# A change to a kernel

A Trainium2 kernel in raw Bass. Each change is traced through the code before it is run; then its result is given, and at the end why.

## The inputs

From the reference program:

~~~python
kernel_name = 'mk_cond_seq_d1_seqx_r2_4a9d24'
_drawn_inputs = setup_inputs
def setup_inputs(seed: int=0):
    np.random.seed(seed)
    _w = jnp.asarray
    def _rec_inputs():
        import jax
        import jax.numpy as jnp
        _rk = jax.random.key(seed)
        x = 7.22e-05 + 1 * jax.random.normal(jax.random.fold_in(_rk, 1), (2, 2048, 512), jnp.float32)
        _lenS = 2048 - jax.random.randint(jax.random.fold_in(_rk, 7), (2,), 0, max(1, 2048 // 4) + 1, jnp.int32)
        _lenS2 = 2048 - jax.random.randint(jax.random.fold_in(_rk, 8), (2,), 0, max(1, 2048 // 4) + 1, jnp.int32)
        cond_1024 = 0.0061147 + 1.02565 * jax.random.normal(jax.random.fold_in(_rk, 11), (2, 512), jnp.float32)
        return (x, cond_1024)
    x, cond_1024 = _rec_inputs()
    def _L0_cond_setup():
        import jax, jax.numpy as jnp
        import numpy as np
        B, L, D, NH, MLP = (4, 1024, 512, 16, 2048)
        KD = D // NH
        EPS = 1e-05
        def layer_norm(x, scale=None):
            mu = jnp.mean(x, axis=-1, keepdims=True)
            var = jnp.var(x, axis=-1, keepdims=True)
            y = (x - mu) * jax.lax.rsqrt(var + EPS)
            return y * scale if scale is not None else y
        def rotary_pos_emb(x):
            dim, seq = (x.shape[-1], x.shape[-2])
            inv_freqs = 10000.0 ** (-jnp.arange(0, dim, 2, dtype=jnp.float32) / dim)
            grid = jnp.arange(seq, dtype=jnp.float32)[:, None] * inv_freqs[None, :]
            sin = jnp.repeat(jnp.sin(grid), 2, axis=-1)
            cos = jnp.repeat(jnp.cos(grid), 2, axis=-1)
            x1, x2 = (x[..., ::2], x[..., 1::2])
            xs = jnp.stack([-x2, x1], axis=-1).reshape(x.shape)
            return x * cos + xs * sin
        key = jax.random.key(seed)
        ks = jax.random.split(key, 11)
        def lin(k, fan_in, fan_out):
            return jax.random.normal(k, (fan_in, fan_out), jnp.float32) / np.sqrt(fan_in)
        return {'x': jax.random.normal(ks[0], (B, L, D), jnp.float32), 't_emb': jax.random.normal(ks[1], (B, 1, D), jnp.float32), 'w_scale': lin(ks[2], D, D), 'w_offset': lin(ks[3], D, D), 'wq': lin(ks[4], D, D), 'wk': lin(ks[5], D, D), 'wv': lin(ks[6], D, D), 'wo': lin(ks[7], D, D), 'mlp_ln_scale': jnp.ones((D,), jnp.float32), 'w1': lin(ks[8], D, MLP), 'w2': lin(ks[9], MLP, D)}
    _L0_cond_all = _L0_cond_setup()
    _L0_cond_in = {k: v for k, v in _L0_cond_all.items() if k in ('w_scale', 'w_offset', 'wq', 'wk', 'wv', 'wo', 'mlp_ln_scale', 'w1', 'w2')}
    del _L0_cond_all
    return {'x': x, 'cond_1024': cond_1024, 'L0_cond_w_scale': _L0_cond_in['w_scale'], 'L0_cond_w_offset': _L0_cond_in['w_offset'], 'L0_cond_wq': _L0_cond_in['wq'], 'L0_cond_wk': _L0_cond_in['wk'], 'L0_cond_wv': _L0_cond_in['wv'], 'L0_cond_wo': _L0_cond_in['wo'], 'L0_cond_mlp_ln_scale': _L0_cond_in['mlp_ln_scale'], 'L0_cond_w1': _L0_cond_in['w1'], 'L0_cond_w2': _L0_cond_in['w2']}
def setup_inputs(seed=0):
    import zlib
    import numpy as np
    out = dict(_drawn_inputs(seed))
    spreads = {'L0_cond_mlp_ln_scale': (1.0, 0.2)}
    factors = {'L0_cond_w_scale': 2.711, 'L0_cond_wq': 4.07, 'L0_cond_wk': 4.092}
    for name, (base, spread) in spreads.items():
        noise = np.random.default_rng([zlib.crc32(name.encode()), seed]).standard_normal(out[name].shape)
        drawn = base * np.exp(spread * noise) if base else spread * noise
        out[name] = jnp.asarray(drawn.astype(out[name].dtype))
    for name, factor in factors.items():
        out[name] = (out[name] * factor).astype(out[name].dtype)
    return out
~~~

## The kernel

This version passes the check below. Parts that the changes do not touch are left out, as marked.

~~~python
from contextlib import ExitStack
import numpy as np
import concourse.bass as bass
from concourse import mybir
F32 = mybir.dt.float32
F32R = mybir.dt.float32r
ALU = mybir.AluOpType
ACT = mybir.ActivationFunctionType
AX = mybir.AxisListType
P = 128
BATCH, SEQ, D, HEADS, MLP = 2, 2048, 512, 16, 2048
KD = D // HEADS
EPS = 1e-5
T = BATCH * SEQ
CH = 512
NCHUNK = T // CH
TT = CH // P
CT = D // P
FT = MLP // P
G = P // KD
JT = SEQ // P
IC = SEQ // CH
NATT = BATCH * CT * IC
HI, LO = 0, 1
# ... lines 25 to 30 left out
def qkv_stage(nc, x, cond, w_scale, w_offset, wq, wk, wv, cos, sin, ident, qk_d, v_d):
    ctx = ExitStack()
    with ctx:
        def sb(name, shape, dt=F32):
            return ctx.enter_context(nc.sbuf_tensor("a_" + name, shape, dt))
        def sem(name):
            return ctx.enter_context(nc.semaphore("a_" + name))
        XR = 2
        RR = 2
        SR = 4
        TILES = 2 * CT
        BANKS = TILES + TT
        PR = 4
# ... lines 44 to 65 left out
        proj = ctx.enter_context(nc.psum_tensor("a_proj", [P, PR, CH], F32))
        turned = ctx.enter_context(nc.psum_tensor("a_turned", [P, CT, CH], F32))
# ... lines 68 to 94 left out
        with nc.Block() as block:
            @block.sync
            def _(sp):
                for s in (*rot_stored, *v_stored):
                    sp.sem_inc(s, 16)
                sp.dma_start(cond_t[:], cond).then_inc(consts_in, 16)
                sp.dma_start(id_t[:], ident).then_inc(consts_in, 16)
                def load_w(n):
                    sp.dma_start(w_in[:, n % 2], weights[n].rearrange("(k p) d -> p k d", p=P)).then_inc(w_in_loaded[n % 2], 16)
                def load_x(c, par):
                    sp.wait_ge(xn_done, (TT + 1) * c)
                    sp.dma_start(x_in[:, par], x_v[c]).then_inc(x_loaded[par], 16)
                load_w(0)
                load_w(1)
                sp.dma_start(x_in[:, 0], x_v[0]).then_inc(x_loaded[0], 16)
                sp.dma_start(cos_t[:], cos).then_inc(consts_in, 16)
                sp.dma_start(sin_t[:], sin).then_inc(consts_in, 16)
                sp.wait_ge(mod_mm, 1)
                load_w(2)
                sp.wait_ge(mod_mm, 2)
                load_w(3)
                sp.wait_ge(w_lo, CT)
                load_w(4)
                def chunk(c, par, i, last):
                    if not last:
                        load_x(c + 1, 1 - par)
                    n0 = (c // IC) * (CT * IC) + c % IC
                    for m in range(TILES):
                        sp.wait_ge(rot_lo, TILES * c + m + 1 + RR)
                        s = m % SR
                        sp.dma_start(qk_d[m // CT][n0 + (m % CT) * IC].rearrange("s p t -> p s t"),
                                     rot_s[:, s].bitcast(F32)).then_inc(rot_stored[s], 16)
                    for a in range(TT):
                        sp.wait_ge(proj_out, BANKS * c + TILES + a + 1 + PR)
                        sp.dma_start(v_d[TT * c + a], v_out[:, a % 2]).then_inc(v_stored[a % 2], 16)
                chunks_in_pairs(sp, NCHUNK // 2, chunk)
                for s in rot_stored:
                    sp.wait_ge(s, 16 * NCHUNK * TILES // SR + 16)
                for s in v_stored:
                    sp.wait_ge(s, 16 * NCHUNK * TT // 2 + 16)
            @block.scalar
            def _(act):
                act.sem_inc(proj_out, PR)
                act.wait_ge(mod_mm, 2)
                act.activation(mod[:].rearrange("p w k b -> p (w k b)"), turned[:, 0, 0:2 * CT * BATCH], ACT.Copy).then_inc(mod_done, 1)
                act.wait_ge(mod_done, 1)
                def norm_std(c):
                    act.wait_ge(stats_done, TT * (c + 1))
                    act.activation(std[:], mv[:, :, 1], ACT.Sqrt, bias=eps[:, 0:1]).then_inc(std_done, 1)
                def modulate(c, b):
                    for k in range(CT):
                        act.wait_ge(turned_done, CT * c + k + 1)
                        act.wait_ge(h_split, CT * c + k + 1)
                        act.activation(h_full[:, k % 2], turned[:, k], ACT.Identity, bias=mod[:, 1, k, bass.ds(b, 1)],
                                       scale=mod[:, 0, k, bass.ds(b, 1)]).then_inc(h_full_done, 1)
                def split_w(n):
                    act.wait_ge(w_in_loaded[n % 2], 16 * (n // 2 + 1))
                    for k in range(CT):
                        act.activation(w[:, n - 2, HI, k], w_in[:, n % 2, k], ACT.Copy).then_inc(w_hi, 1)
                norm_std(0)
                modulate(0, 0)
                for n in (2, 3, 4):
                    split_w(n)
                def chunk(c, par, i, last):
                    if not last:
                        norm_std(c + 1)
                    for m in range(TILES):
                        act.wait_ge(proj_done, BANKS * c + m + 1)
                        act.wait_ge(swapped, TILES * c + m + 1)
                        act.wait_ge(cos_done, TILES * c + m + 1)
                        act.activation(raw[:, m % RR], proj[:, m % PR], ACT.Copy,
                                       scale=float(D) ** -0.5 if m < CT else 1.0).then_inc(proj_out, 1)
                        if m:
                            high(c, m - 1)
                    high(c, TILES - 1)
                    if not last:
                        modulate(c + 1, (i + par) // 2)
                    for a in range(TT):
                        act.wait_ge(proj_done, BANKS * c + TILES + a + 1)
                        act.wait_ge(v_stored[a % 2], 16 * (TT // 2 * c + a // 2) + 16)
                        act.activation(v_out[:, a % 2], proj[:, (TILES + a) % PR], ACT.Copy).then_inc(proj_out, 1)
                def high(c, m):
                    s = m % SR
                    act.wait_ge(rot_done, TILES * c + m + 1 + RR)
                    act.wait_ge(rot_stored[s], 16 * (TILES // SR * c + m // SR) + 16)
                    act.activation(rot_s[:, s, HI], rot[:, m % RR], ACT.Copy).then_inc(rot_hi, 1)
                chunks_in_pairs(act, NCHUNK // 2, chunk)
            @block.vector
            def _(dve):
# ... lines 184 to 188 left out
                def norm(c, par):
# ... lines 190 to 196 left out
                    dve.wait_ge(std_done, c + 1)
                    nc.vector.reciprocal(rstd[:], std[:]).then_inc(xn_done, 1)
                    dve.wait_ge(xn_done, (TT + 1) * c + TT + 2)
                    for a in range(TT):
                        nc.vector.tensor_scalar(xn[:, a], x_in[:, par, a], mv[:, a, 0:1], rstd[:, a:a + 1],
                                                ALU.subtract, ALU.mult).then_inc(xn_done, 1)
                def split_h(c, par):
                    for k in range(CT):
# ... lines 205 to 217 left out
                def chunk(c, par, i, last):
                    if not last:
                        norm(c + 1, 1 - par)
                    at = (c % IC) * CH
                    for m in range(TILES):
                        k = TILES * c + m
                        s = m % RR
                        dve.wait_ge(proj_out, BANKS * c + m + 1 + PR)
                        dve.wait_ge(rot_done, k + 1)
                        dve.nop(nofuse=True)
                        nc.vector.stream_shuffle(swap[:, s], raw[:, s], [lane ^ 1 for lane in range(KD)]).then_inc(swapped, 1)
                        dve.wait_ge(swapped, k + 1 + RR)
                        nc.vector.tensor_tensor(swap[:, s], swap[:, s], sin_t[:, bass.ds(at, CH)], ALU.mult).then_inc(sin_done, 1)
                        dve.wait_ge(sin_done, k + 1)
                        dve.wait_ge(cos_done, k + 1 + RR)
                        dve.wait_ge(rot_lo, k + 1)
                        nc.vector.tensor_tensor(rot[:, s], swap[:, s], by_cos[:, s], ALU.add).then_inc(rot_done, 1)
                    if not last:
                        split_h(c + 1, 1 - par)
                chunks_in_pairs(dve, NCHUNK // 2, chunk)
            @block.gpsimd
            def _(pool):
                pool.sem_inc(cos_done, RR)
                pool.sem_inc(rot_lo, RR)
                pool.wait_ge(consts_in, 64)
                def low(c, m):
                    pool.wait_ge(rot_hi, TILES * c + m + 1)
                    s = m % SR
                    nc.gpsimd.tensor_tensor(rot_s[:, s, LO], rot[:, m % RR], rot_s[:, s, HI].bitcast(F32),
                                            ALU.subtract).then_inc(rot_lo, 1)
                def chunk(c, par, i, last):
                    at = (c % IC) * CH
                    for m in range(TILES):
                        pool.wait_ge(proj_out, BANKS * c + m + 1 + PR)
                        pool.wait_ge(rot_done, TILES * c + m + 1)
                        pool.nop(nofuse=True)
                        nc.gpsimd.tensor_tensor(by_cos[:, m % RR], raw[:, m % RR], cos_t[:, bass.ds(at, CH)],
                                                ALU.mult).then_inc(cos_done, 1)
                        if m:
                            low(c, m - 1)
                    low(c, TILES - 1)
                chunks_in_pairs(pool, NCHUNK // 2, chunk)
            @block.tensor
            def _(pe):
# ... lines 262 to 278 left out
                def chunk(c, par, i, last):
                    pe.wait_ge(h_split, CT * (c + 1) + 2)
                    for m in range(TILES):
                        wi = m // CT
                        pe.wait_ge(w_lo, CT * (wi + 1))
                        pe.wait_ge(proj_out, BANKS * c + m + 1)
                        cols = bass.ds((m % CT) * P, P)
                        for k in range(CT):
                            for n, (x1, x2) in enumerate(((HI, HI), (HI, LO), (LO, HI))):
                                mm = pe.matmul(proj[:, m % PR], w[:, wi, x1, k, cols], h[:, par, x2, k],
                                               start=k == 0 and n == 0, stop=k == CT - 1 and n == 2)
                        mm.then_inc(proj_done, 1)
                    if not last:
                        turn(c + 1)
                    pe.wait_ge(w_lo, 3 * CT)
                    for a in range(TT):
                        pe.wait_ge(proj_out, BANKS * c + TILES + a + 1)
                        rows = bass.ds(a * P, P)
                        for k in range(CT):
                            for n, (x1, x2) in enumerate(((HI, HI), (HI, LO), (LO, HI))):
                                mm = pe.matmul(proj[:, (TILES + a) % PR], h[:, par, x1, k, rows], w[:, 2, x2, k],
                                               start=k == 0 and n == 0, stop=k == CT - 1 and n == 2)
                        mm.then_inc(proj_done, 1)
                chunks_in_pairs(pe, NCHUNK // 2, chunk)
def attention_stage(nc, qk_d, v_d, ident, y_d):
    ctx = ExitStack()
    with ctx:
        def sb(name, shape, dt=F32):
            return ctx.enter_context(nc.sbuf_tensor("b_" + name, shape, dt))
        def sem(name):
            return ctx.enter_context(nc.semaphore("b_" + name))
        ROWS = 3 * KD
        UNITS = G * TT
        AHEAD = 4
        ER = 4
        TURN_AT = 13
        OUT_AT = 2
        POOL_TILES = (0, 1, 3, 6, 7, 9, 10, 12, 13)
        DVE_TILES = (2, 4)
        PE_TILES = tuple(t for t in range(JT) if t not in POOL_TILES + DVE_TILES)
        POOL_ADDS, DVE_ADDS = len(POOL_TILES) - 1, len(DVE_TILES) - 1
        SLOTS = G * JT + 2
        HALF = SEQ // 2
        k_main = sb("k_main", [ROWS + 2, G, SEQ], F32R)
        k_max = sb("k_max", [ROWS, G, SEQ], F32R)
        q_max = sb("q_max", [ROWS, G, CH], F32R)
        q_main = sb("q_main", [ROWS + 2, 2, G, CH], F32R)
        v_t = sb("v_t", [P, JT, P])
        weight = sb("weight", [P, ER, G, CH])
        sum_pool = sb("sum_pool", [P, 2, G, CH])
        sum_dve = sb("sum_dve", [P, G, CH])
        ones = sb("ones", [P, KD])
        id_t = sb("id_t", [P, P])
        half_max = sb("half_max", [P, UNITS, 2])
        top = sb("top", [P, UNITS])
        top_s = sb("top_s", [P, 2, UNITS], F32R)
        top_row = sb("top_row", [UNITS, 2, P])
        y_raw = sb("y_raw", [P, CH])
        inverse = sb("inverse", [P, CH])
        y_out = sb("y_out", [P, 2, CH])
        logits = ctx.enter_context(nc.psum_tensor("b_logits", [P, 2, CH], F32))
        wide = ctx.enter_context(nc.psum_tensor("b_wide", [P, 2, HALF], F32))
        y_ps = ctx.enter_context(nc.psum_tensor("b_y_ps", [P, CH], F32))
        sum_ps = ctx.enter_context(nc.psum_tensor("b_sum_ps", [P, CH], F32))
        id_in = sem("id_in")
        consts = sem("consts")
        q_main_in = [sem(f"q_main_in{i}") for i in range(2)]
        q_max_in = [sem(f"q_max_in{g}") for g in range(G)]
        k_max_in = [sem(f"k_max_in{g}") for g in range(G)]
        kv_in = [sem(f"kv_in{j}") for j in range(IC)]
        top_in = [sem(f"top_in{i}") for i in range(2)]
        main_done = sem("main_done")
        exp_done = sem("exp_done")
        wide_done = sem("wide_done")
        wide_read = sem("wide_read")
        top_done = sem("top_done")
        y_steps = sem("y_steps")
        pool_sum = sem("pool_sum")
        dve_sum = sem("dve_sum")
        sum_done = sem("sum_done")
        y_copied = sem("y_copied")
        inv_done = sem("inv_done")
        y_done = sem("y_done")
        y_stored = [sem(f"y_stored{i}") for i in range(2)]
        def slot(n, s, g):
            last = isinstance(n, int) and n == NATT - 1
            return 2 + SLOTS * n + G * s + g + (2 if s > TURN_AT and not last else 0)
        def turn_slot(n, part):
            return 2 + SLOTS * n + G * (TURN_AT + 1) + part
        def adds_of(tiles, t):
            return max(tiles.index(t), 1)
        def has_unit(s, left):
            return left > (1 if s + AHEAD >= UNITS else 0)
        def chunks(eng, chunk):
            chunk(0, 0, 0, NATT - 1)
            chunk(1, 1, 0, NATT - 2)
            with eng.Fori(1, NATT // 2 - 1) as i:
                chunk(2 * i, 0, i, NATT)
                chunk(2 * i + 1, 1, i, NATT)
            chunk(NATT - 2, 0, NATT // 2 - 1, 1)
            chunk(NATT - 1, 1, NATT // 2 - 1, 0)
        def stack(name, n):
            for r, part in enumerate((HI, HI, LO) if name == "q" else (HI, LO, HI)):
                src = qk_d[0 if name == "q" else 1][n][part]
                yield slice(r * KD, (r + 1) * KD), src.rearrange("(g d) t -> d g t", d=KD)
        with nc.Block() as block:
            @block.sync
            def _(sp):
                for s in y_stored:
                    sp.sem_inc(s, 16)
                sp.dma_start(id_t[:], ident).then_inc(id_in, 16)
                def load_q_max(n, g):
                    for rows, src in stack("q", n):
                        sp.dma_start(q_max[rows, g].bitcast(F32), src[:, g]).then_inc(q_max_in[g], 16)
                def load_k_max(quad, g):
                    for r, part in enumerate((HI, LO, HI)):
                        src = qk_d[1][bass.ds(IC * quad, IC), part, g * KD:(g + 1) * KD, :].rearrange("j d t -> d j t")
                        sp.dma_start(k_max[r * KD:(r + 1) * KD, g].bitcast(F32).rearrange("d (j t) -> d j t", t=CH),
                                     src).then_inc(k_max_in[g], 16)
                def load_q_main(n, par):
# ... lines 399 to 409 left out
                def store_y(quad, ic, par):
                    sp.dma_start(y_d[(quad // CT) * (IC * CT) + ic * CT + quad % CT], y_out[:, par]).then_inc(y_stored[par], 16)
                for g in range(G):
                    load_k_max(0, g)
# ... lines 414 to 417 left out
                for g in range(G):
                    sp.wait_ge(wide_done, 2 * TT * (g + 1))
                    load_q_max(1, g)
                sp.wait_ge(exp_done, 4)
                load_top(0)
                def chunk(n, ic, left):
                    par = ic % 2
                    quad = n // IC
                    if left:
                        sp.wait_ge(main_done, 2 + SLOTS * n)
                        load_q_main(n + 1, 1 - par)
                    for g in range(G):
                        if left > 1:
                            sp.wait_ge(wide_done, 2 * (UNITS * (n + 1) + TT * (g + 1)))
                            load_q_max(n + 2, g)
                            if ic == IC - 2:
                                load_k_max(quad + 1, g)
                        if g == 1 and not (isinstance(n, int) and n == 0):
                            sp.wait_ge(y_done, n + 1)
                            store_y(quad if ic else quad - 1, (ic - 1) % IC, 1 - par)
                        if g and left and ic == IC - 1:
                            sp.wait_ge(y_steps, JT * n + TT * g + ER)
                            load_kv(quad + 1, g - 1)
                    if left:
                        sp.wait_ge(exp_done, turn_slot(n, 1) + 3)
                        load_top(1 - par)
                        if ic == IC - 1:
                            sp.wait_ge(y_steps, JT * (n + 1) + ER)
                            load_kv(quad + 1, IC - 1)
                for ic in range(IC):
                    chunk(ic, ic, NATT)
                with sp.Fori(1, NATT // IC - 1) as quad:
                    for ic in range(IC):
                        chunk(IC * quad + ic, ic, NATT)
                for ic in range(IC):
                    chunk(NATT - IC + ic, ic, IC - 1 - ic)
                sp.wait_ge(y_done, NATT + 1)
                store_y(NATT // IC - 1, IC - 1, 1)
                for s in y_stored:
                    sp.wait_ge(s, 16 * NATT // 2 + 16)
            @block.scalar
            def _(act):
                act.sem_inc(exp_done, 2)
                act.sem_inc(y_copied, 1)
                def turned(k, part):
                    act.wait_ge(main_done, k + 1)
                    act.activation(top_row[:, part], logits[0:UNITS, k % 2 if isinstance(k, int) else part, 0:P],
                                   ACT.Copy).then_inc(exp_done, 1)
                def copy_y(n):
                    act.wait_ge(y_steps, JT * (n + 1) + ER)
                    act.wait_ge(y_done, n + 1)
                    act.activation(y_raw[:], y_ps[:], ACT.Copy).then_inc(y_copied, 1)
                for part in (HI, LO):
                    turned(part, part)
                def chunk(n, par, i, left):
                    for s in range(JT):
                        act.wait_ge(y_steps, JT * n + s + 1)
                        old, when = (s - ER) % JT, n - (s < ER)
                        if old in POOL_TILES:
                            act.wait_ge(pool_sum, POOL_ADDS * when + adds_of(POOL_TILES, old) + POOL_ADDS)
                        if old in DVE_TILES:
                            act.wait_ge(dve_sum, DVE_ADDS * when + adds_of(DVE_TILES, old) + DVE_ADDS)
                        for g in range(G):
                            act.wait_ge(main_done, slot(n, s, g) + 1)
                            act.activation(weight[:, s % ER, g], logits[:, g % 2], ACT.Exp).then_inc(exp_done, 1)
                        if s == 0 and not (isinstance(n, int) and n == 0):
                            copy_y(n - 1)
                        if s == TURN_AT and left:
                            for part in (HI, LO):
                                act.wait_ge(main_done, turn_slot(n, part) + 1)
                                act.activation(top_row[:, part], logits[0:UNITS, part, 0:P], ACT.Copy).then_inc(exp_done, 1)
                chunks(act, chunk)
                copy_y(NATT - 1)
            @block.vector
            def _(dve):
                dve.sem_inc(wide_read, 2)
                dve.sem_inc(y_done, 1)
                dve.sem_inc(dve_sum, DVE_ADDS)
                nc.vector.memset(ones[:], 1.0).then_inc(consts, 1)
                nc.vector.memset(k_main[ROWS:ROWS + 2].bitcast(F32), -1.0).then_inc(consts, 1)
                def maximum(k, u):
                    for half in range(2):
                        dve.wait_ge(wide_done, k + half + 1)
                        nc.vector.reduce_max(half_max[:, u, half:half + 1], wide[:, half], AX.X).then_inc(wide_read, 1)
                def tops(n):
                    dve.wait_ge(wide_read, 2 * UNITS * (n + 1) + 2)
                    nc.vector.tensor_tensor(top[:], half_max[:, :, 0], half_max[:, :, 1], ALU.max).then_inc(top_done, 1)
                    dve.wait_ge(top_done, 3 * n + 1)
                    nc.vector.tensor_copy(top_s[:, HI], top[:]).then_inc(top_done, 1)
                    dve.wait_ge(top_done, 3 * n + 2)
                    nc.vector.tensor_tensor(top_s[:, LO], top[:], top_s[:, HI].bitcast(F32), ALU.subtract).then_inc(top_done, 1)
                def finish(n, par, i):
                    dve.wait_ge(sum_done, n + 3)
                    dve.wait_ge(y_copied, n + 2)
                    dve.wait_ge(y_stored[par], 16 * i + 16)
                    nc.vector.reciprocal(inverse[:], sum_ps[:]).then_inc(inv_done, 1)
                    dve.wait_ge(inv_done, n + 1)
                    nc.vector.tensor_tensor(y_out[:, par], y_raw[:], inverse[:], ALU.mult).then_inc(y_done, 1)
                for u in range(UNITS + AHEAD):
                    if u == UNITS:
                        tops(0)
                    maximum(2 * u, u % UNITS)
                def chunk(n, par, i, left):
                    for s in range(JT):
                        if has_unit(s, left):
                            maximum(2 * (UNITS * (n + 1) + s + AHEAD), (s + AHEAD) % UNITS)
                        if left and s + AHEAD == UNITS - 1:
                            tops(n + 1)
                        if s == OUT_AT and not (isinstance(n, int) and n == 0):
                            finish(n - 1, 1 - par, i - 1 + par)
                        t = s - 1
                        if t in DVE_TILES[1:]:
                            k = DVE_TILES.index(t)
                            dve.wait_ge(exp_done, slot(n, t, G - 1) + 3)
                            if k == 1:
                                dve.wait_ge(sum_done, n + 2)
                            else:
                                dve.wait_ge(dve_sum, DVE_ADDS * n + k - 1 + DVE_ADDS)
                            first = weight[:, DVE_TILES[0] % ER] if k == 1 else sum_dve[:]
                            nc.vector.tensor_tensor(sum_dve[:], first, weight[:, t % ER], ALU.add).then_inc(dve_sum, 1)
                chunks(dve, chunk)
                finish(NATT - 1, 1, NATT // 2 - 1)
            @block.gpsimd
            def _(pool):
                pool.sem_inc(pool_sum, POOL_ADDS)
                def chunk(n, par, i, left):
                    for k, t in enumerate(POOL_TILES[1:], 1):
                        pool.wait_ge(exp_done, slot(n, t, G - 1) + 3)
                        if k == 1:
                            pool.wait_ge(sum_done, n + 1)
                        else:
                            pool.wait_ge(pool_sum, POOL_ADDS * n + k - 1 + POOL_ADDS)
                        first = weight[:, POOL_TILES[0] % ER] if k == 1 else sum_pool[:, par]
                        nc.gpsimd.tensor_tensor(sum_pool[:, par], first, weight[:, t % ER], ALU.add).then_inc(pool_sum, 1)
                chunks(pool, chunk)
            @block.tensor
            def _(pe):
                pe.sem_inc(y_steps, ER)
                pe.sem_inc(sum_done, 2)
                pe.wait_ge(consts, 2)
                pe.wait_ge(id_in, 16)
                def max_part(k, n, u, half, part):
                    g, a = u // TT, u % TT
                    if a == 0 and half == part == 0:
                        pe.wait_ge(q_max_in[g], 48 * (n + 1))
                        pe.wait_ge(k_max_in[g], 48 * (n // IC + 1))
                    if part == 0:
                        pe.wait_ge(wide_read, k + 1)
                    at = half * HALF + part * CH
                    mm = pe.matmul(wide[:, half, part * CH:(part + 1) * CH], q_max[:, g, a * P:(a + 1) * P],
                                   k_max[:, g, at:at + CH], start=True, stop=True)
                    if part:
                        mm.then_inc(wide_done, 1)
                def turn(k, n, part):
                    if part == 0:
                        pe.wait_ge(top_done, 3 * (n + 1))
                    pe.wait_ge(exp_done, k + 1)
                    pe.transpose(logits[0:UNITS, part, 0:P], top_s[:, part].bitcast(F32), id_t[:]).then_inc(main_done, 1)
                def main(n, par, s, g):
                    pe.wait_ge(exp_done, slot(n, s, g) + 1)
                    pe.matmul(logits[:, g % 2], k_main[:, g, s * P:(s + 1) * P], q_main[:, par, g],
                              start=True, stop=True).then_inc(main_done, 1)
                def with_v(n, s):
                    pe.wait_ge(exp_done, slot(n, s, G - 1) + 3)
                    if s == 0:
                        pe.wait_ge(y_copied, n + 1)
                    for g in range(G):
                        head = slice(g * KD, (g + 1) * KD)
                        mm = pe.matmul(y_ps[head], v_t[:, s, head], weight[:, s % ER, g], start=s == 0, stop=s == JT - 1)
                    if s in PE_TILES:
                        if s == PE_TILES[0]:
                            pe.wait_ge(y_done, n + 1)
                        for g in range(G):
                            mm = pe.matmul(sum_ps[g * KD:(g + 1) * KD], ones[:], weight[:, s % ER, g],
                                           start=s == PE_TILES[0], stop=False)
                    mm.then_inc(y_steps, 1)
                def sums(n, par):
                    pe.wait_ge(pool_sum, POOL_ADDS * (n + 1) + POOL_ADDS)
                    pe.wait_ge(dve_sum, DVE_ADDS * (n + 1) + DVE_ADDS)
                    for part, last in ((sum_pool[:, par], False), (sum_dve[:], True)):
                        for g in range(G):
                            mm = pe.matmul(sum_ps[g * KD:(g + 1) * KD], ones[:], part[:, g],
                                           start=False, stop=last)
                    mm.then_inc(sum_done, 1)
                for u in range(UNITS + AHEAD):
                    if u == UNITS + 2:
                        for part in (HI, LO):
                            turn(part, 0, part)
                    for half in range(2):
                        for part in range(2):
                            max_part(2 * u + half, u // UNITS, u % UNITS, half, part)
                def chunk(n, par, i, left):
                    pe.wait_ge(q_main_in[par], 48 * (i + 1))
                    pe.wait_ge(top_in[par], 32 * (i + 1))
                    for s in range(JT):
                        if s % TT == 0:
                            pe.wait_ge(kv_in[s // TT], 64 * (n // IC + 1))
                        if has_unit(s, left):
                            u = s + AHEAD
                            k = 2 * (UNITS * (n + 1) + u)
                            unit = (n + 1 + u // UNITS, u % UNITS)
                            main(n, par, s, 0)
                            max_part(k, *unit, 0, 0)
                            max_part(k, *unit, 0, 1)
                            main(n, par, s, 1)
                            max_part(k + 1, *unit, 1, 0)
                            main(n, par, s, 2)
                            max_part(k + 1, *unit, 1, 1)
                            main(n, par, s, 3)
                        else:
                            for g in range(G):
                                main(n, par, s, g)
                        if s:
                            with_v(n, s - 1)
                        if s == OUT_AT and not (isinstance(n, int) and n == 0):
                            sums(n - 1, 1 - par)
                        if s == TURN_AT and left:
                            for part in (HI, LO):
                                turn(turn_slot(n, part), n + 1, part)
                    with_v(n, JT - 1)
                chunks(pe, chunk)
                sums(NATT - 1, 1)
def mlp_stage(nc, x, y_d, wo, ln_scale, w1, w2, ident, out):
    ctx = ExitStack()
    with ctx:
        def sb(name, shape, dt=F32):
            return ctx.enter_context(nc.sbuf_tensor("c_" + name, shape, dt))
        def sem(name):
            return ctx.enter_context(nc.semaphore("c_" + name))
        SPLIT_AT = {2: 0, 4: 1, 6: 2, 8: 3}
        WO_AT = {4: 0, 6: 1, 8: 2, 10: 3}
        ADD_AT = {5: 0, 7: 1, 9: 2, 11: 3}
        NORM_AT = 12
        PIECES = CT + CT * CT + FT
        GROUP = CT + FT // CT
# ... lines 653 to 668 left out
        up_ps = ctx.enter_context(nc.psum_tensor("c_up_ps", [P, 2, CH], F32))
        aux_ps = ctx.enter_context(nc.psum_tensor("c_aux_ps", [P, 2, CH], F32))
        out_ps = ctx.enter_context(nc.psum_tensor("c_out_ps", [P, TT, D], F32))
# ... lines 672 to 707 left out
        def chunks(eng, chunk):
            chunk(0, 0)
            with eng.Fori(0, NCHUNK // 2 - 1) as i:
                chunk(2 * i + 1, 1)
                chunk(2 * i + 2, 0)
            chunk(NCHUNK - 1, 1)
# ... lines 714 to 717 left out
        with nc.Block() as block:
            @block.sync
            def _(sp):
                for s in stored:
                    sp.sem_inc(s, 16)
                sp.dma_start(id_t[:], ident).then_inc(consts_in, 16)
                sp.dma_start(scale[:], ln_scale).then_inc(consts_in, 16)
                def load_piece(k):
                    if k >= TT:
                        sp.wait_ge(piece_lo, k - TT + 1)
                    sp.dma_start(x1[:, 1, k % TT], pieces[k][0]).then_inc(piece_in[k % TT], 16)
                def load_y(c):
                    for a in range(TT):
                        sp.dma_start(xn[:, a].rearrange("p (q t) -> p q t", q=CT),
                                     y_v[c][:, :, a * P:(a + 1) * P]).then_inc(y_in[a], 16)
                def store(c, par):
                    sp.wait_ge(out_done, TT * (c + 1) + TT)
                    sp.dma_start(out_v[c], x1[:, par]).then_inc(stored[par], 16)
                for k in range(CT):
                    load_piece(k)
                load_y(0)
                sp.dma_start(x1[:, 0], x_v[0]).then_inc(x_in[0], 16)
                for k in group(0):
                    load_piece(k)
                def chunk(c, par):
                    if not is_first(c):
                        store(c - 1, 1 - par)
                    if not is_last(c):
                        sp.wait_ge(turned, CT * (c + 1))
                        load_y(c + 1)
                        if is_first(c):
                            for k in range(CT + GROUP, PIECES):
                                load_piece(k)
                            sp.wait_ge(piece_lo, PIECES)
                        sp.wait_ge(stored[1 - par], 16 * ((c + 1) // 2) + 16)
                        sp.dma_start(x1[:, 1 - par], x_v[c + 1]).then_inc(x_in[1 - par], 16)
                chunks(sp, chunk)
                store(NCHUNK - 1, 1)
                for s in stored:
                    sp.wait_ge(s, 16 * NCHUNK // 2 + 16)
            @block.scalar
            def _(act):
                act.sem_inc(gelu_done, 2)
                act.wait_ge(consts_in, 32)
                act.wait_ge(eps_set, 1)
                def piece_high(k):
                    act.wait_ge(piece_in[k % TT], 16 * (k // TT + 1))
                    act.activation(pieces[k][1], x1[:, 1, k % TT], ACT.Copy).then_inc(piece_hi, 1)
                def norm_std(c):
                    act.wait_ge(stats_done, TT * (c + 1))
                    act.activation(std[:], mv[:, :, 1], ACT.Sqrt, bias=eps[:, 0:1]).then_inc(std_done, 1)
                def h_high(c):
                    for k in range(CT):
                        act.wait_ge(turned, CT * c + k + 1)
                        act.activation(h[:, HI, k], aux_ps[:, k % 2], ACT.Copy, scale=scale[:, k:k + 1]).then_inc(h_hi, 1)
                for k in range(CT):
                    piece_high(k)
                norm_std(0)
                h_high(0)
                for k in group(0):
                    piece_high(k)
                def chunk(c, par):
                    for f in range(FT):
                        n = FT * c + f
                        act.wait_ge(up_done, n + 1)
                        act.wait_ge(act_split, n + 1)
                        act.activation(act_f[:, f % 2], up_ps[:, f % 2], ACT.Gelu_apprx_tanh).then_inc(gelu_done, 1)
                        act.wait_ge(gelu_done, n + 3)
                        act.wait_ge(down_done, n + 1)
                        act.activation(act_s[:, f % 2, HI], act_f[:, f % 2], ACT.Copy).then_inc(act_hi, 1)
                        if is_first(c) and f < CT - 1:
                            for k in group(f + 1):
                                piece_high(k)
                        if f == NORM_AT and not is_last(c):
                            norm_std(c + 1)
                    if not is_last(c):
                        h_high(c + 1)
                chunks(act, chunk)
            @block.vector
            def _(dve):
# ... lines 798 to 812 left out
                def add_x(c, par, a):
                    if a == 0:
                        dve.wait_ge(x_in[par], 16 * (c // 2 + 1))
                    dve.wait_ge(wo_done, TT * c + a + 3)
                    nc.vector.tensor_tensor(x1[:, par, a], aux_ps[:, a % 2], x1[:, par, a], ALU.add).then_inc(x1_done, 1)
                    dve.wait_ge(x1_done, TT * c + a + 1)
                    nc.vector.bn_stats(stats[:, a], x1[:, par, a]).then_inc(stats_in, 1)
# ... lines 820 to 822 left out
                def norm(c, par):
                    dve.wait_ge(std_done, c + 1)
                    nc.vector.reciprocal(rstd[:], std[:]).then_inc(xn_done, 1)
                    dve.wait_ge(xn_done, (TT + 1) * c + 1)
                    for a in range(TT):
                        nc.vector.tensor_scalar(xn[:, a], x1[:, par, a], mv[:, a, 0:1], rstd[:, a:a + 1],
                                                ALU.subtract, ALU.mult).then_inc(xn_done, 1)
                def h_low(c):
                    for k in range(CT):
                        dve.wait_ge(h_hi, CT * c + k + 1)
                        nc.vector.scalar_tensor_tensor(h[:, LO, k], aux_ps[:, k % 2], scale[:, k:k + 1], h[:, HI, k].bitcast(F32),
                                                       ALU.mult, ALU.subtract).then_inc(h_split, 1)
                for k in range(CT):
                    piece_low(k)
# ... lines 837 to 846 left out
                def chunk(c, par):
                    more = not is_last(c)
                    for f in range(FT):
                        n = FT * c + f
                        dve.wait_ge(act_hi, n + 1)
                        nc.vector.tensor_tensor(act_s[:, f % 2, LO], act_f[:, f % 2], act_s[:, f % 2, HI].bitcast(F32),
                                                ALU.subtract).then_inc(act_split, 1)
                        if is_first(c) and f < CT - 1:
                            for k in group(f + 1):
                                piece_low(k)
                        if f in SPLIT_AT and more:
                            split_y(c + 1, SPLIT_AT[f])
                        if f in ADD_AT and more:
                            add_x(c + 1, 1 - par, ADD_AT[f])
                        if f == NORM_AT and more:
                            norm(c + 1, 1 - par)
                    if more:
                        h_low(c + 1)
                    dve.wait_ge(down_done, FT * (c + 1) + 2)
                    for a in range(TT):
                        nc.vector.tensor_tensor(x1[:, par, a], out_ps[:, a], x1[:, par, a], ALU.add).then_inc(out_done, 1)
                chunks(dve, chunk)
            @block.tensor
            def _(pe):
# ... lines 871 to 873 left out
                TERMS = ((HI, HI), (HI, LO), (LO, HI))
# ... lines 875 to 916 left out
                def chunk(c, par):
                    more = not is_last(c)
                    for f in range(FT):
                        up(c, f)
                        if f in WO_AT and more:
                            project(c + 1, WO_AT[f])
                        if f == FT - 1 and more:
                            turn(c + 1, 0)
                            turn(c + 1, 1)
                        if f:
                            down(c, f - 1)
                    if more:
                        turn(c + 1, 2)
                        turn(c + 1, 3)
                    down(c, FT - 1)
                chunks(pe, chunk)
def tables():
    inv = np.float32(10000.0) ** (-np.arange(0, KD, 2, dtype=np.float32) / np.float32(KD))
    grid = np.repeat(inv.astype(np.float32), 2)[:, None] * np.arange(SEQ, dtype=np.float32)[None, :]
    sign = np.tile(np.array([-1.0, 1.0], np.float32), KD // 2)[:, None]
    return np.tile(np.cos(grid), (G, 1)), np.tile(np.sin(grid) * sign, (G, 1)), np.eye(P, dtype=np.float32)
def layer_kernel(nc, x, cond, w_scale, w_offset, wq, wk, wv, wo, ln_scale, w1, w2, cos, sin, ident, out):
    qk_d = nc.dram_tensor("qk_scratch", (2, NATT, 2, P, CH), F32, kind="Internal").ap()
    v_d = nc.dram_tensor("v_scratch", (T // P, P, D), F32, kind="Internal").ap()
    y_d = nc.dram_tensor("y_scratch", (NATT, P, CH), F32, kind="Internal").ap()
# ... lines 942 to 944 left out
def kernel(x, cond_1024, L0_cond_w_scale, L0_cond_w_offset, L0_cond_wq, L0_cond_wk, L0_cond_wv, L0_cond_wo,
# ... lines 946 to 951 left out
    inputs = {
        "x": x, "cond": cond, "w_scale": L0_cond_w_scale, "w_offset": L0_cond_w_offset, "wq": L0_cond_wq,
        "wk": L0_cond_wk, "wv": L0_cond_wv, "wo": L0_cond_wo, "ln_scale": ln_scale, "w1": L0_cond_w1,
        "w2": L0_cond_w2, "cos": cos, "sin": sin, "ident": ident,
    }
    nc = bacc.Bacc("TRN2", target_bir_lowering=False, num_devices=1)
    arrays, args = {}, []
    for name, a in inputs.items():
        a = np.ascontiguousarray(a)
        arrays[f"in_{name}"] = a
        args.append(nc.dram_tensor(f"in_{name}", a.shape, mybir.dt.from_np(a.dtype), kind="ExternalInput").ap())
    out = nc.dram_tensor("out_0", (BATCH, SEQ, D), F32, kind="ExternalOutput").ap()
# ... lines 964 to 966 left out
~~~

## The check

Each version is built for the chip and then run in the instruction-level simulator with its race detector on. The run must end, and the outputs must be finite and agree with the reference within bounds. A version can fail by a data race, a semaphore race, a deadlock, NaN or inf, wrong values, a read of memory that it has not written, or a refusal by the build. The simulator fills memory that was never written with NaN and refuses most reads of bytes that still belong to an earlier tile. The race detector takes semaphore waits and drains, with what follows from them, as order. Queue order serves between TensorE's matmuls and transposes, except in the row-tile case below; on another engine it does not order a compute instruction's write after an earlier compute instruction's read, whatever the distance. It also counts as data races, when nothing orders them, two engines on one PSUM bank and 32-partition quadrant, reads included; two matmuls from different row tiles of one tiling mode into one bank and quadrant; and two Pool instructions in which different Q7 cores both read or both write the same 16 partitions, the cores being counted from each operand's start partition. A wait on an engine's compute instruction covers its earlier compute instructions. Most reads of SBUF or PSUM bytes last written under another tensor's name are refused, padding included.

## Change 1, to the kernel above

~~~diff
--- before.py
+++ after.py
@@ -310,13 +310,14 @@
         ROWS = 3 * KD
         UNITS = G * TT
         AHEAD = 4
-        ER = 4
+        ER = 8
         TURN_AT = 13
-        OUT_AT = 2
-        POOL_TILES = (0, 1, 3, 6, 7, 9, 10, 12, 13)
-        DVE_TILES = (2, 4)
+        OUT_AT = 1
+        POOL_TILES = (0, 2, 4, 5, 7, 8, 10, 12, 13)
+        DVE_TILES = (1, 3, 6, 9)
         PE_TILES = tuple(t for t in range(JT) if t not in POOL_TILES + DVE_TILES)
-        POOL_ADDS, DVE_ADDS = len(POOL_TILES) - 1, len(DVE_TILES) - 1
+        POOL_ADDS = len(POOL_TILES) - 1
+        DVE_ADDS = G * (len(DVE_TILES) - 1)
         SLOTS = G * JT + 2
         HALF = SEQ // 2
         k_main = sb("k_main", [ROWS + 2, G, SEQ], F32R)
@@ -334,7 +335,7 @@
         top_s = sb("top_s", [P, 2, UNITS], F32R)
         top_row = sb("top_row", [UNITS, 2, P])
         y_raw = sb("y_raw", [P, CH])
-        inverse = sb("inverse", [P, CH])
+        sum_raw = sb("sum_raw", [P, CH])
         y_out = sb("y_out", [P, 2, CH])
         logits = ctx.enter_context(nc.psum_tensor("b_logits", [P, 2, CH], F32))
         wide = ctx.enter_context(nc.psum_tensor("b_wide", [P, 2, HALF], F32))
@@ -357,7 +358,7 @@
         dve_sum = sem("dve_sum")
         sum_done = sem("sum_done")
         y_copied = sem("y_copied")
-        inv_done = sem("inv_done")
+        sum_copied = sem("sum_copied")
         y_done = sem("y_done")
         y_stored = [sem(f"y_stored{i}") for i in range(2)]
         def slot(n, s, g):
@@ -467,6 +468,9 @@
                     act.wait_ge(y_steps, JT * (n + 1) + ER)
                     act.wait_ge(y_done, n + 1)
                     act.activation(y_raw[:], y_ps[:], ACT.Copy).then_inc(y_copied, 1)
+                def copy_sums(n):
+                    act.wait_ge(sum_done, n + 3)
+                    act.activation(sum_raw[:], sum_ps[:], ACT.Copy).then_inc(sum_copied, 1)
                 for part in (HI, LO):
                     turned(part, part)
                 def chunk(n, par, i, left):
@@ -476,29 +480,39 @@
                         if old in POOL_TILES:
                             act.wait_ge(pool_sum, POOL_ADDS * when + adds_of(POOL_TILES, old) + POOL_ADDS)
                         if old in DVE_TILES:
-                            act.wait_ge(dve_sum, DVE_ADDS * when + adds_of(DVE_TILES, old) + DVE_ADDS)
+                            act.wait_ge(dve_sum, DVE_ADDS * when + G * adds_of(DVE_TILES, old) + DVE_ADDS)
                         for g in range(G):
                             act.wait_ge(main_done, slot(n, s, g) + 1)
                             act.activation(weight[:, s % ER, g], logits[:, g % 2], ACT.Exp).then_inc(exp_done, 1)
                         if s == 0 and not (isinstance(n, int) and n == 0):
                             copy_y(n - 1)
+                        if s == OUT_AT + 1 and not (isinstance(n, int) and n == 0):
+                            copy_sums(n - 1)
                         if s == TURN_AT and left:
                             for part in (HI, LO):
                                 act.wait_ge(main_done, turn_slot(n, part) + 1)
                                 act.activation(top_row[:, part], logits[0:UNITS, part, 0:P], ACT.Copy).then_inc(exp_done, 1)
                 chunks(act, chunk)
                 copy_y(NATT - 1)
+                copy_sums(NATT - 1)
             @block.vector
             def _(dve):
                 dve.sem_inc(wide_read, 2)
-                dve.sem_inc(y_done, 1)
                 dve.sem_inc(dve_sum, DVE_ADDS)
                 nc.vector.memset(ones[:], 1.0).then_inc(consts, 1)
                 nc.vector.memset(k_main[ROWS:ROWS + 2].bitcast(F32), -1.0).then_inc(consts, 1)
-                def maximum(k, u):
-                    for half in range(2):
-                        dve.wait_ge(wide_done, k + half + 1)
-                        nc.vector.reduce_max(half_max[:, u, half:half + 1], wide[:, half], AX.X).then_inc(wide_read, 1)
+                def maximum(k, u, half):
+                    dve.wait_ge(wide_done, k + 1)
+                    nc.vector.reduce_max(half_max[:, u, half:half + 1], wide[:, half], AX.X).then_inc(wide_read, 1)
+                def add(n, k, g):
+                    t = DVE_TILES[k]
+                    dve.wait_ge(exp_done, slot(n, t, g) + 3)
+                    if k == 1:
+                        dve.wait_ge(sum_done, n + 2)
+                    else:
+                        dve.wait_ge(dve_sum, DVE_ADDS * (n + 1) + G * (k - 2) + g + 1)
+                    first = weight[:, DVE_TILES[0] % ER, g] if k == 1 else sum_dve[:, g]
+                    nc.vector.tensor_tensor(sum_dve[:, g], first, weight[:, t % ER, g], ALU.add).then_inc(dve_sum, 1)
                 def tops(n):
                     dve.wait_ge(wide_read, 2 * UNITS * (n + 1) + 2)
                     nc.vector.tensor_tensor(top[:], half_max[:, :, 0], half_max[:, :, 1], ALU.max).then_inc(top_done, 1)
@@ -506,41 +520,34 @@
                     nc.vector.tensor_copy(top_s[:, HI], top[:]).then_inc(top_done, 1)
                     dve.wait_ge(top_done, 3 * n + 2)
                     nc.vector.tensor_tensor(top_s[:, LO], top[:], top_s[:, HI].bitcast(F32), ALU.subtract).then_inc(top_done, 1)
-                def finish(n, par, i):
-                    dve.wait_ge(sum_done, n + 3)
-                    dve.wait_ge(y_copied, n + 2)
-                    dve.wait_ge(y_stored[par], 16 * i + 16)
-                    nc.vector.reciprocal(inverse[:], sum_ps[:]).then_inc(inv_done, 1)
-                    dve.wait_ge(inv_done, n + 1)
-                    nc.vector.tensor_tensor(y_out[:, par], y_raw[:], inverse[:], ALU.mult).then_inc(y_done, 1)
                 for u in range(UNITS + AHEAD):
                     if u == UNITS:
                         tops(0)
-                    maximum(2 * u, u % UNITS)
+                    maximum(2 * u, u % UNITS, 0)
+                    maximum(2 * u + 1, u % UNITS, 1)
                 def chunk(n, par, i, left):
+                    adds = [(k, g) for k in range(1, len(DVE_TILES)) for g in range(G)]
                     for s in range(JT):
-                        if has_unit(s, left):
-                            maximum(2 * (UNITS * (n + 1) + s + AHEAD), (s + AHEAD) % UNITS)
+                        for half in range(2):
+                            if has_unit(s, left):
+                                maximum(2 * (UNITS * (n + 1) + s + AHEAD) + half, (s + AHEAD) % UNITS, half)
+                            if adds and DVE_TILES[adds[0][0]] < s:
+                                add(n, *adds.pop(0))
                         if left and s + AHEAD == UNITS - 1:
                             tops(n + 1)
-                        if s == OUT_AT and not (isinstance(n, int) and n == 0):
-                            finish(n - 1, 1 - par, i - 1 + par)
-                        t = s - 1
-                        if t in DVE_TILES[1:]:
-                            k = DVE_TILES.index(t)
-                            dve.wait_ge(exp_done, slot(n, t, G - 1) + 3)
-                            if k == 1:
-                                dve.wait_ge(sum_done, n + 2)
-                            else:
-                                dve.wait_ge(dve_sum, DVE_ADDS * n + k - 1 + DVE_ADDS)
-                            first = weight[:, DVE_TILES[0] % ER] if k == 1 else sum_dve[:]
-                            nc.vector.tensor_tensor(sum_dve[:], first, weight[:, t % ER], ALU.add).then_inc(dve_sum, 1)
                 chunks(dve, chunk)
-                finish(NATT - 1, 1, NATT // 2 - 1)
             @block.gpsimd
             def _(pool):
                 pool.sem_inc(pool_sum, POOL_ADDS)
+                pool.sem_inc(y_done, 1)
+                def finish(n, par, i):
+                    pool.wait_ge(y_copied, n + 2)
+                    pool.wait_ge(y_stored[par], 16 * i + 16)
+                    pool.wait_ge(sum_copied, n + 1)
+                    nc.gpsimd.tensor_tensor(y_out[:, par], y_raw[:], sum_raw[:], ALU.divide).then_inc(y_done, 1)
                 def chunk(n, par, i, left):
+                    if not (isinstance(n, int) and n == 0):
+                        finish(n - 1, 1 - par, i - 1 + par)
                     for k, t in enumerate(POOL_TILES[1:], 1):
                         pool.wait_ge(exp_done, slot(n, t, G - 1) + 3)
                         if k == 1:
@@ -550,6 +557,7 @@
                         first = weight[:, POOL_TILES[0] % ER] if k == 1 else sum_pool[:, par]
                         nc.gpsimd.tensor_tensor(sum_pool[:, par], first, weight[:, t % ER], ALU.add).then_inc(pool_sum, 1)
                 chunks(pool, chunk)
+                finish(NATT - 1, 1, NATT // 2 - 1)
             @block.tensor
             def _(pe):
                 pe.sem_inc(y_steps, ER)
@@ -586,7 +594,8 @@
                         mm = pe.matmul(y_ps[head], v_t[:, s, head], weight[:, s % ER, g], start=s == 0, stop=s == JT - 1)
                     if s in PE_TILES:
                         if s == PE_TILES[0]:
-                            pe.wait_ge(y_done, n + 1)
+                            if not (isinstance(n, int) and n == 0):
+                                pe.wait_ge(sum_copied, n)
                         for g in range(G):
                             mm = pe.matmul(sum_ps[g * KD:(g + 1) * KD], ones[:], weight[:, s % ER, g],
                                            start=s == PE_TILES[0], stop=False)
@@ -617,12 +626,11 @@
                             k = 2 * (UNITS * (n + 1) + u)
                             unit = (n + 1 + u // UNITS, u % UNITS)
                             main(n, par, s, 0)
-                            max_part(k, *unit, 0, 0)
-                            max_part(k, *unit, 0, 1)
                             main(n, par, s, 1)
-                            max_part(k + 1, *unit, 1, 0)
+                            for half in range(2):
+                                for part in range(2):
+                                    max_part(k + half, *unit, half, part)
                             main(n, par, s, 2)
-                            max_part(k + 1, *unit, 1, 1)
                             main(n, par, s, 3)
                         else:
                             for g in range(G):
~~~

### Trace

**Step 1. The diff, hunk by hunk.**
- Constants: ER 4→8 (`weight` slots), OUT_AT 2→1, new tile lists, and `DVE_ADDS` = 4·3 = 12.
- Buffers and semaphores: `inverse` becomes `sum_raw` at the same size, and `inv_done` becomes `sum_copied`.
- ScalarE: new `copy_sums` reads the `sum_ps` bank, writes `sum_raw` and increments `sum_copied`. The `dve_sum` release threshold is scaled by G.
- VectorE: `maximum` works per half, adds run per head g, and `finish` and the `y_done` seed are removed.
- Pool: gains the `y_done` seed and `finish` with `ALU.divide`, at the start of each chunk but the first and after the last.
- TensorE: the first `sum_ps` matmul waits `sum_copied` instead of `y_done`. The four `max_part` calls now sit between heads 1 and 2.

**Step 2. Space.** Per partition in KiB: `k_main` 32, `k_max` 32, `q_max` 8, `q_main` 16, `v_t` 8, `weight` 8·4·512·4 B = 64, `sum_pool` 16, `sum_dve` 8, `y_raw` 2, `sum_raw` 2, `y_out` 4. These make 192. The small ones (`ones` 128 B, `id_t` 512 B, `half_max` 128 B, `top` 64 B, `top_s` 128 B, `top_row` 1024 B) bring it to about 194. The Trainium skill's SBUF page gives about 208 KiB usable, so 14 KiB remain. PSUM stays at 2+4+1+1 = 8 banks.

**Step 3. Tile lists.** Pool has 0,2,4,5,7,8,10,12,13; VectorE has 1,3,6,9; `PE_TILES` is therefore (11,14,15). All 16 tiles are covered once. `POOL_ADDS` stays 8.

**Step 4. Is a `weight` slot overwritten early?** `y_steps` starts at 8. ScalarE at tile s waits `JT * n + s + 1`, which is reached once step s−8 has completed.
- n=0, s=8: threshold 9, one step done, slot 0 released by TensorE. Old tile 0 also needs `pool_sum` ≥ 0+1+8 = 9, the first Pool add, which reads tiles 0 and 2.
- s=9: old tile 1 needs `dve_sum` ≥ 4·1+12 = 16. The seed is 12 and the four k=1 adds give 16; those adds read tile 1.
- s=11: old tile 3 has index 1 and also needs 16. s=14: old tile 6 needs 20.
- n=1, s=1: old tile 9, when=0, needs 12+12 = 24, all twelve adds.
- n=0, s=1: when=−1 gives −12+12+12 = 12, met by the seed.

JT is a multiple of 8, so slots line up across chunks. All three reader engines are covered.

**Step 5. VectorE adds.** The list holds 12 entries, with at most two popped per s when the tile is below s. k=1 (tile 3) runs at s=4,5; k=2 (tile 6) at s=7,8; k=3 (tile 9) at s=10,11. The list empties on every chunk, including the last, because the pop is outside `has_unit`.

For input, `exp_done` after the Exp of (n,s,g) is 2+2+66n+4s+g+1 = slot+3, the value waited on. For the chain, add (n,k−1,g) leaves 12+12n+4(k−2)+g+1, which is the `dve_sum` wait written. Head g of `sum_dve` is therefore complete before it is read.

Overwriting `sum_dve` at k=1 waits `sum_done` n+2. From seed 2, `sums(n-1)` leaves n+2, so TensorE has read the old sums.

**Step 6. Maxima.** Indices are `2*u` and `2*u+1`, then `2*(...)+half`, each waiting k+1: the old numbers. At n=0, s=11, `tops(1)` waits 66; 32 units give 64 plus seed 2. `half_max` is rewritten from s=12, after `tops` waited on `top_done` for the instruction that read it, so that write-after-read has a wait.

**Step 7. TensorE reorder.** `max_part` waits `wide_read` k+1 at part 0 of each half, which means the same half of the previous unit has been read. Part 1 follows on the same queue. Could this block? At step s the second half needs VectorE's second maximum of s−1, preceded by an add whose tile is below s−1. That tile's mains were issued earlier and its Exps need only slot releases eight tiles back. `main` for head 2 needs Exp of head 0, already issued. There is no cycle.

**Step 8. `sum_ps`.** The old VectorE reads are gone; ScalarE reads it in `copy_sums(n-1)` at s=2 after `sum_done` n+2, and `sum_copied` becomes n.
- n=0: tile 11 starts the bank with no wait, and nobody has read it.
- n=1: `sums(0)` at s=1, copy at s=2 gives 1, and tile 11 (issued at s=12) waits 1.
- n=31: it waits 31. After the last chunk, `sums(31)` gives 34 and `copy_sums(31)` waits 34.

Between tile 15 and `sums` the only `with_v` step is `with_v(n,0)`, tile 0 is not in `PE_TILES`, and the mains and maxima write other banks, so the accumulation group is intact. Each 32-partition quadrant has its own start at tile 11, matching the skill's PSUM rule on zero regions. The ScalarE read never shares a moment with a TensorE write there.

**Step 9. `sum_raw` reuse.** `copy_sums` has no wait for Pool's previous read. Is that a race? Before it on ScalarE, `copy_y(n-1)` ran at s=0 with `act.wait_ge(y_done, n+1)`, i.e. value n. `y_done` is seeded 1 and `finish(n-2)` brings it to n, so Pool has finished reading both `sum_raw` and `y_raw`. After the last chunk, `copy_y(31)` again precedes `copy_sums(31)`. That wait closes it.

**Step 10. Pool `finish`.** It waits `y_copied` n+2 (seed 1, plus n+1 copies), `sum_copied` n+1, and `y_stored[par]`. finish(0,0,0) needs 16, the seed; finish(2,0,1) needs 32, the store of chunk 0; finish(31,1,15) needs 256, the seed plus 15 odd stores, the last issued for 29 in sync chunk 30. SP's last wait of 33 is met by 1+32. All operands are SBUF, which Pool may access, on all 128 partitions, so each core keeps its own partitions. `sum_raw` has an Exp sum in every row, so the divisor is positive. The skill does not say whether Pool's tensor_tensor takes divide.

**Step 11. Is there a circle through Pool?** Pool in chunk n stalls until ScalarE s=2, which needs `sums(n-1)`, which needs Pool's adds of n−1; those are earlier on Pool's queue. ScalarE at s=0,2,4,5 needs releases of tiles 8,10,12,13 of n−1, also earlier. Tile 0 of n is needed only at s=8. TensorE at s=1 needs `y_copied` from ScalarE s=0, which needs `with_v(n-1,15)`, already issued. Everything moves forward.

**Step 12. Other ER and removed waits.** SP's `y_steps` thresholds carry ER and the seed does too, so their meaning is unchanged. `load_kv` and `load_top` bodies are left out and unchanged. `y_done` now has Pool as its only incrementer, and its waits name exact counts. Chunk-parity `sum_pool` reuse still waits `sum_done` n+1, i.e. `sums(n-2)`.

**Step 13. Weighing.** No race, missing count or cycle was found. The riskiest new access is ScalarE's overwrite of `sum_raw`, closed by the `y_done` wait in the preceding `copy_y`. The remaining doubt is the builder's acceptance of divide on Pool. The forecast is a pass.

Verdict before the run: it passes the check (chance of passing: 86 in 100).

### Result

The version was refused by the build.

~~~text
AssertionError: tensor_tensor on nc.gpsimd: divide with in0 dt.float32, in1 dt.float32 and out dt.float32 has no Pool-engine datapath: with a floating-point out the Pool engine runs only pow, or add, subtract and mult on floating-point inputs (neuron-cc: NCC_IBIR766 "the Pool engine only supports pow/add/subtract/mult for float TensorTensor", or NCC_IXCG966 / NCC_IXCG083 when in0 is a 32- or 64-bit integer); use nc.vector.tensor_tensor
  line 559, in _: chunks(pool, chunk)
  line 375, in chunks: chunk(1, 1, 0, NATT - 2)
  line 550, in chunk: finish(n - 1, 1 - par, i - 1 + par)
  line 547, in finish: nc.gpsimd.tensor_tensor(y_out[:, par], y_raw[:], sum_raw[:], ALU.divide).then_inc(y_done, 1)
~~~

## Trying a fix

The assertion comes from `finish` on Pool: `tensor_tensor` with `ALU.divide`, where `in0`, `in1` and `out` are all float32. For a floating-point output Pool's `tensor_tensor` runs only pow, or add, subtract and mult on floating-point inputs. The build reached it in `chunk(1, 1, 0, NATT - 2)`, since chunk 0 skips `finish`. Change 1 set it off by moving the division from VectorE's `reciprocal` and multiply to this one instruction; steps 10 and 13 only doubted it. It is the only printed `ALU.divide`. The repair can supply the inverse before Pool, which may still multiply. VectorE can invert `sum_raw` in place after `sum_copied`, with a semaphore for Pool. This keeps ScalarE's early release of `sum_ps` and Pool as writer of `y_out`.

~~~diff
--- before.py
+++ after.py
@@ -360,4 +360,5 @@
         y_copied = sem("y_copied")
         sum_copied = sem("sum_copied")
+        inv_done = sem("inv_done")
         y_done = sem("y_done")
         y_stored = [sem(f"y_stored{i}") for i in range(2)]
@@ -514,4 +515,7 @@
                     first = weight[:, DVE_TILES[0] % ER, g] if k == 1 else sum_dve[:, g]
                     nc.vector.tensor_tensor(sum_dve[:, g], first, weight[:, t % ER, g], ALU.add).then_inc(dve_sum, 1)
+                def invert(n):
+                    dve.wait_ge(sum_copied, n + 1)
+                    nc.vector.reciprocal(sum_raw[:], sum_raw[:]).then_inc(inv_done, 1)
                 def tops(n):
                     dve.wait_ge(wide_read, 2 * UNITS * (n + 1) + 2)
@@ -536,5 +540,8 @@
                         if left and s + AHEAD == UNITS - 1:
                             tops(n + 1)
+                        if s == OUT_AT + 1 and not (isinstance(n, int) and n == 0):
+                            invert(n - 1)
                 chunks(dve, chunk)
+                invert(NATT - 1)
             @block.gpsimd
             def _(pool):
@@ -544,6 +551,6 @@
                     pool.wait_ge(y_copied, n + 2)
                     pool.wait_ge(y_stored[par], 16 * i + 16)
-                    pool.wait_ge(sum_copied, n + 1)
-                    nc.gpsimd.tensor_tensor(y_out[:, par], y_raw[:], sum_raw[:], ALU.divide).then_inc(y_done, 1)
+                    pool.wait_ge(inv_done, n + 1)
+                    nc.gpsimd.tensor_tensor(y_out[:, par], y_raw[:], sum_raw[:], ALU.mult).then_inc(y_done, 1)
                 def chunk(n, par, i, left):
                     if not (isinstance(n, int) and n == 0):
~~~

Pool now multiplies, which the message allows. `inv_done` reaches n+1 after `invert(n)`, and the next `copy_sums` follows Pool's read through `y_done`, so `sum_raw` has no open overwrite. VectorE inverts after its maxima of s=2, and ScalarE's copy there needs only maxima up to s=1, so no circle arises. One semaphore and no SBUF are added. The remaining risk is a race or cycle in change 1 that the build error hid; a pass is likely. Chance of passing: 88 in 100.

The patched version passed the check.

The pass confirms that Pool's multiply builds and that the in-place `reciprocal` with its `inv_done` waits is free of races and deadlock in the simulator; the patched version was not run on a chip. The patch cures the fault. It gives up part of the change: VectorE again runs a `reciprocal` over all CH values, and at s=2 its queue now waits for ScalarE's copy, as does everything behind it.

## Why change 1 failed

The deciding rule comes from the build's message: Pool has no datapath for a floating-point quotient of two tensors, wherever the operands lie and however the waits are counted. Before change 1 these lines were protected because `finish` ran wholly on VectorE, with `reciprocal` followed by `ALU.mult`, and Pool's printed `tensor_tensor` instructions were adds, subtractions and multiplications.

The trace in hindsight. Step 10 stopped short. It checked memory, partitions and the sign of the divisor, then left open whether Pool takes a divide. Step 13 named "the builder's acceptance of divide on Pool" as the remaining doubt, yet it forecast a pass, which was false, and the verdict gave that 86 in 100. Legality of memory and partitions was allowed to stand in for legality of the ALU operation.

The printed code gave a warning but no proof. Every other printed Pool `tensor_tensor` uses `ALU.mult`, `ALU.subtract` or `ALU.add`, while the removed code formed the quotient on VectorE. `ALU.divide` was the one new pairing of engine and operation. The exact list of allowed operations is only in the message.

Steps 2, 4 and 10 hold in their numbers: 192 KiB for the large buffers, `dve_sum` thresholds 16, 20 and 24, and the `y_stored` wait of 256. The trace named no second fault, and the patched version, which keeps the rest of change 1, showed none in the check. Step 9's argument still serves there: the `y_done` wait in `copy_y` also covers VectorE's access to `sum_raw`, because Pool waits for `inv_done` before it reads.

To carry over. When a change moves arithmetic to Pool, check the ALU operation together with the dtypes, not only memory and partitions. A float `tensor_tensor` there with `ALU.divide` is refused, while `ALU.mult` by an inverse formed on VectorE builds.
